# A change to a kernel

A Trainium2 kernel in raw Bass. Each change is traced through the code before it is run; then its result is given, and at the end why.

## The inputs

From the reference program:

~~~python
kernel_name = 'mk_audio_tower_d1_tok_audfeat768_r4_5dee88'
~~~

The reference program's inputs, by name, type and shape:

~~~text
x: float32 [64, 90, 250]
L0_tok_W: float32 [192, 1440]
L0_tok_b: float32 [192]
L0_attn_W_qkv: float32 [192, 576]
L0_attn_b_qkv: float32 [576]
L0_ffn_norm_scale: float32 [192]
L0_ffn_gate_w: float32 [16, 192]
L0_ffn_gate_b: float32 [16]
L0_ffn_mlp1_w: float32 [16, 768, 192]
L0_ffn_mlp1_b: float32 [16, 768]
L0_ffn_mlp2_w: float32 [16, 192, 384]
L0_ffn_mlp2_b: float32 [16, 192]
~~~

## The kernel

This version passes the check below. Parts that the changes do not touch are left out, as marked.

~~~python
from contextlib import ExitStack
import concourse.bass as bass
from concourse import mybir
F32 = mybir.dt.float32
F16 = mybir.dt.float16
I32 = mybir.dt.int32
U32 = mybir.dt.uint32
ALU = mybir.AluOpType
ACT = mybir.ActivationFunctionType
AX = mybir.AxisListType
CLIPS, CHANNELS, PATCH, SEQ = 64, 90, 16, 15
TOKENS = CLIPS * SEQ
TILES = 8
TT = TOKENS // TILES
FEAT = CHANNELS * PATCH
FC = 12
FK = FEAT // FC
H = 192
HC = 2
HK = H // HC
E, K, I = 16, 4, 384
IC = I // 128
SLOTS = 128
SLOT_BITS = 7
MT = TOKENS * K // SLOTS + E - 1
PAIRS = TILES * K
AHEAD = 2
EPS = 1e-5
LIMIT, ALPHA = 7.0, 1.702
SCALE = 1.0 / float(H) ** 0.5
OFF_CLIP = -1.0e30
ROW = H + E
W1E = HC * 2 * I
W2E = IC * H
RING = 3
FIRST = 3
POOL_HOTS = 9
def audio_tower_kernel(nc, x, tok_w, tok_b, qkv_w, qk_b, v_b, norm_scale, gate_w, gate_b,
                       w1, b1, w2, b2, out):
    ctx = ExitStack()
    with ctx:
        def sb(name, shape, dt=F32):
            return ctx.enter_context(nc.sbuf_tensor(name, shape, dt))
        def sem(name):
            return ctx.enter_context(nc.semaphore(name))
        t_rows = nc.dram_tensor("t_rows", (TOKENS, ROW), F32).ap()
        w1_sb = sb("w1_sb", [128, E * W1E])
        w2_sb = sb("w2_sb", [128, E * W2E])
        tokw = sb("tokw", [128, FC * H])
        tokw_sb = tokw[0:FK, :].rearrange("p (c n) -> p c n", c=FC)
        qkvw = sb("qkvw", [128, HC * 3 * H])
        qkvw_sb = qkvw[0:HK, :].rearrange("p (c n) -> p c n", c=HC)
        gatew_sb = sb("gatew_sb", [HK, HC, E])
        b2_sb = sb("b2_sb", [E, H])
        tokb_sb = sb("tokb_sb", [TT, H])
# ... lines 56 to 61 left out
        before = sb("before", [TT, SLOTS], F16)
        ones = sb("ones", [TT, SLOTS], F16)
        iota_e = sb("iota_e", [TT, E])
        iota_s = sb("iota_s", [TT, SLOTS], F16)
        iota_m = sb("iota_m", [128, MT])
        token_id = sb("token_id", [TT, TILES])
        pad_row = sb("pad_row", [SLOTS, 2])
        lower = sb("lower", [128, E, E])
        eps_sb = sb("eps_sb", [TT, 1])
        minus_half = sb("minus_half", [TT, 2])
        uc = sb("uc", [TT, 2, H])
# ... lines 73 to 89 left out
        int_sb = qk_all[:, 0:3 * 160].bitcast(I32).rearrange("p (a n) -> p a n", a=3)
# ... lines 91 to 94 left out
        psums = sb("psums", [TT, TILES])
        rsum = sb("rsum", [TT, TILES])
# ... lines 97 to 99 left out
        topi = sb("topi", [TT, TILES, 8], U32)
        topif = sb("topif", [TT, TILES, K])
        nh = TILES * K * E
        hot = tokw[0:TT, 0:nh].rearrange("p (i k e) -> p i k e", i=TILES, k=K)
        prod = tokw[0:TT, nh:2 * nh].rearrange("p (i k e) -> p i k e", i=TILES, k=K)
        mask = sb("mask", [TT, TILES, E], F16)
        dv = sb("dv", [TT, TILES, K])
        ev = sb("ev", [TT, TILES, K])
        es = sb("es", [TT, TILES])
        route = sb("route", [TT, TILES, K])
        comb = sb("comb", [TT, TILES, E])
        comb_prod = qkvw[0:TT, E * E:E * E + K * TILES * E].rearrange("p (k i e) -> p k i e", k=K, i=TILES)
        combT = sb("combT", [E, TILES, TT])
        cnt_c = sb("cnt_c", [E, 4])
        cnt_ci = sb("cnt_ci", [E, 2], I32)
        upto = sb("upto", [E, E])
        iota_c = sb("iota_c", [E, MT])
        ended = sb("ended", [E, MT], F16)
        cnt_i = sb("cnt_i", [128, E], I32)
        cnt_t = sb("cnt_t", [128, E], I32)
        base_prod = qkvw[:, 0:E * E].rearrange("p (e f) -> p e f", e=E)
        base = sb("base", [128, E])
        base_s = sb("base_s", [128, E])
        o = E * E + K * TILES * E
        pos_e = qkvw[0:TT, o:o + TILES * E].rearrange("p (i e) -> p i e", i=TILES)
        o += TILES * E
        pos = qkvw[0:TT, o:o + PAIRS]
        pos_i = qkvw[0:TT, o + PAIRS:o + 4 * PAIRS].bitcast(I32).rearrange("p (a c) -> p a c", a=3)
        pos_f = qkvw[0:TT, o + 4 * PAIRS:o + 6 * PAIRS].rearrange("p (a c) -> p a c", a=2)
        owner = sb("owner", [1, MT], I32)
        pad_now = sb("pad_now", [SLOTS, MT])
        get_row = sb("get_row", [SLOTS, MT], U32)
# ... lines 132 to 143 left out
        lo_hot = half[:, 0:nl].rearrange("p (c s) -> p c s", c=PAIRS)
        hi_val = half[:, nl:nl + 2 * nr].rearrange("p (c v m) -> p c v m", c=PAIRS, v=2)
        bank = [ctx.enter_context(nc.psum_tensor(f"bank{n}", [128, 512], F32)) for n in range(8)]
# ... lines 147 to 152 left out
        ps_o = bank[7][0:TT, 0:H]
        ps_tT = bank[1][0:HK, 0:HC * TT].rearrange("p (c t) -> p c t", c=HC)
        ps_gate = bank[1][0:TT, HC * TT:HC * TT + E]
        ps_cntc = bank[7][0:E, 0:1]
        ps_end = bank[7][0:E, 1:2]
        ps_owner = bank[7][0:1, 2:2 + MT]
        ps_rank = bank[4][0:TT, 0:TILES * E]
        ps_cnt = bank[5][0:128, 0:E]
        ps_rows = bank[6][0:SLOTS, 0:2 * MT]
        ps_cT = [bank[n][0:E, 0:4 * TT].rearrange("p (c t) -> p c t", c=4) for n in (0, 1)]
        ps_b2 = [bank[n][0:TT, 0:2 * H].rearrange("p (c t) -> p c t", c=2) for n in (4, 5, 2, 7)]
        ps_glu = bank[0][:, 0:I]
        ps_lin = bank[1][:, 0:I]
        ps_aT = bank[2][:, 0:IC * SLOTS].rearrange("p (c t) -> p c t", c=IC)
        ps_xT = bank[3][0:HK, 0:HC * SLOTS].rearrange("p (c t) -> p c t", c=HC)
        ps_y = bank[4][:, 0:H]
        s_x = [sem(f"s_x{c}") for c in range(RING)]
        s_first = [sem(f"s_first{n}") for n in range(FIRST)]
        s_small = sem("s_small")
        s_qkvw = sem("s_qkvw")
        s_w1 = sem("s_w1")
        s_w2 = sem("s_w2")
        N_SMALL = 7
        s_pool = sem("s_pool")
        s_const = sem("s_const")
        s_iotas = sem("s_iotas")
# ... lines 179 to 192 left out
        s_prob = sem("s_prob")
# ... lines 194 to 208 left out
        s_topi = sem("s_topi")
        s_rsum = sem("s_rsum")
        s_bn = sem("s_bn")
        s_dve = sem("s_dve")
        s_mask = sem("s_mask")
        s_rank = sem("s_rank")
# ... lines 215 to 219 left out
        s_cTc = sem("s_cTc")
        s_b2 = sem("s_b2")
        s_b2c = sem("s_b2c")
        s_cntc = sem("s_cntc")
        s_end = sem("s_end")
        s_ended = sem("s_ended")
        s_own = sem("s_own")
        s_owner = sem("s_owner")
        s_pos = sem("s_pos")
# ... lines 229 to 252 left out
        def wait(eng, s, value):
            if not isinstance(value, int) or value > 0:
                eng.wait_ge(s, value)
        def slot_steps(eng, step):
            whole = (MT - 2) // RING
            for c in range(RING + 1):
                step(0, c)
            with eng.Fori(1, whole) as g:
                for c in range(1, RING + 1):
                    step(g, c)
            for c in range(1, MT - RING * whole):
                step(whole, c)
        block = ctx.enter_context(nc.Block())
        @block.sync
        def _(sp):
            for n in range(FIRST):
                c = slice(n * FC // FIRST, (n + 1) * FC // FIRST)
                sp.dma_start(tokw_sb[:, c, :], tok_w[:, c, :]).then_inc(s_first[n], 16)
                sp.dma_start(x_ring[:, 0, c], x[0][:, c, :]).then_inc(s_first[n], 16)
            def load_expert(e):
                sp.dma_start(w1_sb[0:HK, e * W1E:(e + 1) * W1E], w1[e]).then_inc(s_w1, 16)
                sp.dma_start(w2_sb[:, e * W2E:(e + 1) * W2E], w2[e]).then_inc(s_w2, 16)
            for i in range(1, TILES):
                if i >= RING:
                    sp.wait_ge(s_emb, i - RING + 1)
                sp.dma_start(x_ring[:, i % RING], x[i]).then_inc(s_x[i % RING], 16)
                if i == 1:
                    sp.dma_start(tokb_sb[:, :], tok_b.broadcast_to([TT, H])).then_inc(s_small, 16)
                    sp.dma_start(vb_sb[:, :], v_b.broadcast_to([TT, H])).then_inc(s_small, 16)
                    sp.dma_start(nscale_sb[:, :], norm_scale.broadcast_to([TT, H])).then_inc(s_small, 16)
                    sp.dma_start(gateb_sb[:, :], gate_b.broadcast_to([TT, E])).then_inc(s_small, 16)
                    sp.dma_start(qkb_sb[:, :], qk_b).then_inc(s_small, 16)
                    sp.dma_start(gatew_sb[:, :, :], gate_w).then_inc(s_small, 16)
                    sp.dma_start(b2_sb[:, :], b2).then_inc(s_small, 16)
                    sp.dma_start(qkvw_sb[:, :, :], qkv_w).then_inc(s_qkvw, 16)
                if i == RING - 1:
                    sp.dma_start(w1_sb[HK:HK + 1, :].rearrange("p (e c n) -> p e c n", e=E, c=HC)[:, :, HC - 1, :],
                                 b1).then_inc(s_w1, 16)
                if i >= RING:
# ... lines 292 to 307 left out
        def _(pool):
            n = 0
            def link(ins):
                nonlocal n
                n += 1
                ins.then_inc(s_pool, 1)
                pool.wait_ge(s_pool, n)
# ... lines 315 to 324 left out
            g.affine_select(out=cm, in_=cm, compare_op=ALU.is_ge, fill=OFF_CLIP, base=SEQ - 1,
                            pattern=[[SEQ, TT // SEQ], [0, SEQ]], channel_multiplier=-1).then_inc(s_const, 1)
            g.memset(ones[:, :], 1.0).then_inc(s_const, 1)
            link(g.memset(before[:, :], 1.0))
            g.affine_select(out=before[:, :], in_=before[:, :], compare_op=ALU.is_ge, fill=0.0, base=-1,
                            pattern=[[1, SLOTS]], channel_multiplier=-1).then_inc(s_const, 1)
            link(g.memset(lower[:, :, :], 1.0))
            g.affine_select(out=lower[:, :, :], in_=lower[:, :, :], compare_op=ALU.is_ge, fill=0.0, base=-1,
                            pattern=[[1, E], [-1, E]], channel_multiplier=0).then_inc(s_const, 1)
            link(g.memset(upto[:, :], 1.0))
            g.affine_select(out=upto[:, :], in_=upto[:, :], compare_op=ALU.is_ge, fill=0.0, base=0,
                            pattern=[[1, E]], channel_multiplier=-1).then_inc(s_const, 1)
            pool.wait_ge(s_const, 6)
            g.memset(xT[HK:HK + 1, :, :], 1.0).then_inc(s_const, 1)
            pool.wait_ge(s_const, 7)
            g.iota(int_sb[:, 0, :], pattern=[[1, 160]], base=0, channel_multiplier=0).then_inc(s_iotas, 1)
            g.iota(int_sb[:, 1, 0:TILES], pattern=[[TT, TILES]], base=0, channel_multiplier=1).then_inc(s_iotas, 1)
            g.iota(int_sb[:, 2, 0:1], pattern=[[1, 1]], base=TOKENS, channel_multiplier=1).then_inc(s_iotas, 1)
            def root(i):
                pool.wait_ge(s_stat, i + 1)
                link(g.tensor_tensor(var_eps[:, i:i + 1], mv[:, i, 1:2], eps_sb[:, :], ALU.add))
                g.tensor_tensor(rstd[:, i:i + 1], var_eps[:, i:i + 1], minus_half[:, 0:1], ALU.pow).then_inc(s_rstd, 1)
            def v_bias(i):
                pool.wait_ge(s_hn, i + 1)
                g.tensor_tensor(h[:, i, :], h[:, i, :], vb_sb[:, :], ALU.add).then_inc(s_vb, 1)
            def root2(i):
                pool.wait_ge(s_stat2, i + 1)
                g.tensor_scalar(var2[:, i, 0:1], mv2[:, i, 1:2], 1.0, EPS, ALU.mult, ALU.add)
                link(g.tensor_scalar(var2[:, i, 1:2], mv2[:, i, 1:2], 1.0 + EPS, EPS * EPS, ALU.mult, ALU.add))
                g.tensor_tensor(rstd2[:, i, :], var2[:, i, :], minus_half[:, :], ALU.pow).then_inc(s_rstd2, 1)
            def add_norm2(i):
                pool.wait_ge(s_rstd2, i + 1)
                link(g.tensor_scalar(ln2[:, i, :], h[:, i, :], mv2[:, i, 0:1], rstd2[:, i, 0:1],
                                     ALU.subtract, ALU.mult))
                pool.wait_ge(s_u, i + 1)
                g.tensor_tensor(h[:, i, :], h[:, i, :], ln2[:, i, :], ALU.add).then_inc(s_base, 1)
# ... lines 361 to 364 left out
            for i in range(TILES + 2):
                if i >= 2:
                    root2(i - 2)
                if i + AHEAD < TILES:
                    root(i + AHEAD)
                if i >= 2:
                    add_norm2(i - 2)
                if i + AHEAD < TILES:
                    v_bias(i + AHEAD)
            pool.wait_ge(s_route, 1)
            for k in range(K):
                ins = g.tensor_tensor(comb_prod[:, k], hot[:, :, k, :],
                                      route[:, :, k].unsqueeze(2).to_broadcast([TT, TILES, E]), ALU.mult)
            link(ins)
            link(g.tensor_tensor(comb_prod[:, 0:2], comb_prod[:, 0:2], comb_prod[:, 2:4], ALU.add))
            g.tensor_tensor(comb[:, :, :], comb_prod[:, 0], comb_prod[:, 1], ALU.add).then_inc(s_comb, 1)
            pool.wait_ge(s_pos, 1)
            for c in range(PAIRS - POOL_HOTS, PAIRS):
                g.tensor_scalar(lo_hot[:, c, :], iota_s[:, :], pos_f[:, 0, c:c + 1], None,
                                ALU.is_equal).then_inc(s_hot_pool, 1)
            def gather(m, slot):
                g.indirect_dma_start(out=xg[slot], out_offset=None, in_=t_rows,
                                     in_offset=bass.IndirectOffsetOnAxis(ap=get_row[:, m:m + 1], axis=0),
                                     ).then_inc(s_got[slot], 16)
# ... lines 389 to 414 left out
        def _(act):
# ... lines 416 to 472 left out
            def copy_aT(j):
                act.wait_ge(s_aT, j + 1)
                wait(act, s_y, j)
                a.copy(aT[:, :, :], ps_aT).then_inc(s_aTc, 1)
# ... lines 477 to 480 left out
                a.activation(ysb[slot], ps_y, ACT.Copy, scale=weight[:, slot:slot + 1]).then_inc(s_yc, 1)
            copy_xT(0, 0)
            def step(gi, c):
                j = RING * gi + c
                first = isinstance(j, int) and j == 0
                if not first:
                    copy_aT(j - 1)
                act.wait_ge(s_gluc, j + 1)
                wait(act, s_gs, j)
                a.activation(sig, glu, ACT.Sigmoid, scale=ALPHA).then_inc(s_sig, 1)
                if not (isinstance(j, int) and j == MT - 1):
                    copy_xT(j + 1, (c + 1) % RING)
                if not first:
                    copy_y(j - 1, (c - 1) % RING)
# ... lines 495 to 498 left out
        def _(dve):
            d = nc.vector
            n = 0
            def link(ins):
                nonlocal n
                n += 1
                ins.then_inc(s_dve, 1)
                dve.wait_ge(s_dve, n)
            dve.wait_ge(s_iotas, 3)
            d.tensor_copy(iota_e[:, :], int_sb[0:TT, 0, 0:E])
            d.tensor_copy(iota_s[:, :], int_sb[0:TT, 0, 0:SLOTS])
            d.tensor_copy(iota_m[:, :], int_sb[:, 0, 0:MT])
            d.tensor_copy(token_id[:, :], int_sb[0:TT, 1, 0:TILES])
            d.tensor_copy(iota_c[:, :], int_sb[0:E, 0, 0:MT])
            link(d.tensor_copy(pad_row[:, 0:1], int_sb[:, 2, 0:1]))
            d.tensor_scalar(pad_row[:, 1:2], pad_row[:, 0:1], -1.0, None, ALU.mult)
            dve.wait_ge(s_small, 16 * N_SMALL)
            def embed(i):
                dve.wait_ge(s_emb, i + 1)
                d.tensor_tensor(h[:, i, :], ps_emb, tokb_sb[:, :], ALU.add).then_inc(s_h, 1)
                dve.wait_ge(s_h, i + 1)
                link(d.bn_stats(bn[:, i, :], h[:, i, :]))
                d.bn_aggr(mv[:, i, :], bn[:, i, :]).then_inc(s_stat, 1)
            def normalise(i):
                dve.wait_ge(s_rstd, i + 1)
                d.tensor_scalar(hn[:, i, :], h[:, i, :], mv[:, i, 0:1], rstd[:, i:i + 1],
                                ALU.subtract, ALU.mult).then_inc(s_hn, 1)
# ... lines 526 to 535 left out
            def copy_qk(i):
# ... lines 537 to 539 left out
                d.tensor_tensor(qk[:, i % 2], ps_qk, qkb_sb[:, :].unsqueeze(2).to_broadcast([HK, 4, TT]),
                                ALU.add).then_inc(s_qkc, 1)
            def residual_and_pick(i, j):
                if i == TILES - 1:
                    dve.wait_ge(s_prob, i + 1)
                    d.reciprocal(rsum[:, i:i + 1], psums[:, i:i + 1]).then_inc(s_rsum, 1)
                if i < TILES:
                    dve.wait_ge(s_rsum, i + 1)
                    dve.wait_ge(s_vb, i + 1)
                    dve.wait_ge(s_o, i + 1)
                    d.scalar_tensor_tensor(out=h[:, i, :], in0=ps_o, scalar=rsum[:, i:i + 1], in1=h[:, i, :],
                                           op0=ALU.mult, op1=ALU.add).then_inc(s_h2, 1)
                if j >= 0:
                    dve.wait_ge(s_gate, j + 1)
                    d.tensor_tensor(logits[:, j, :], ps_gate, gateb_sb[:, :], ALU.add).then_inc(s_logit, 1)
                if i < TILES:
                    dve.wait_ge(s_h2, i + 1)
                    d.bn_stats(bn[:, i, :], h[:, i, :]).then_inc(s_bn, 1)
                if j >= 0:
                    dve.wait_ge(s_logit, j + 1)
                    d.max(top[:, j, :], logits[:, j, :]).then_inc(s_top, 1)
                if i < TILES:
                    dve.wait_ge(s_bn, i + 1)
                    d.bn_aggr(mv2[:, i, :], bn[:, i, :]).then_inc(s_stat2, 1)
                if j >= 0:
                    dve.wait_ge(s_top, j + 1)
                    d.max_index(topi[:, j, :], top[:, j, :], logits[:, j, :]).then_inc(s_topi, 1)
                if i < TILES:
                    dve.wait_ge(s_stat2, i + 1)
                    if i >= 2:
                        dve.wait_ge(s_t, i - 1)
                    d.scalar_tensor_tensor(out=uc[:, i % 2, :], in0=h[:, i, :], scalar=mv2[:, i, 0:1],
                                           in1=nscale_sb[:, :], op0=ALU.subtract, op1=ALU.mult).then_inc(s_u, 1)
            def normalise2(i):
                dve.wait_ge(s_rstd2, i + 1)
                dve.wait_ge(s_u, i + 1)
                d.tensor_scalar(hn[:, i, :], uc[:, i % 2, :], rstd2[:, i, 1:2], None, ALU.mult).then_inc(s_t, 1)
            for i in range(AHEAD):
                embed(i)
                normalise(i)
            dve.wait_ge(s_const, 2)
            for i in range(TILES + 4):
                if 1 <= i <= TILES:
                    scores(i - 1)
                if i >= 2:
                    residual_and_pick(i - 2, i - 4)
                if i + AHEAD < TILES:
                    embed(i + AHEAD)
                if 2 <= i < TILES + 2:
                    normalise2(i - 2)
                if i < TILES:
                    copy_qk(i)
                if i + AHEAD < TILES:
                    normalise(i + AHEAD)
            dve.wait_ge(s_topi, TILES)
            d.tensor_tensor(dv[:, :, :], top[:, :, 0:K], top[:, :, 0:1].to_broadcast([TT, TILES, K]),
                            ALU.subtract).then_inc(s_dv, 1)
            link(d.tensor_copy(topif[:, :, :], topi[:, :, 0:K]))
            hot3 = tokw[0:TT, 0:nh].rearrange("p (c e) -> p c e", e=E)
            prod3 = tokw[0:TT, nh:2 * nh].rearrange("p (c e) -> p c e", e=E)
            link(d.tensor_tensor(hot3, topif[:, :, :].rearrange("p i k -> p (i k)").unsqueeze(2)
                                 .to_broadcast([TT, PAIRS, E]),
                                 iota_e[:, :].unsqueeze(1).to_broadcast([TT, PAIRS, E]), ALU.is_equal))
            with nc.allow_low_precision("counts of 0 and 1 are exact"):
                d.tensor_reduce(mask[:, :, :], hot[:, :, :, :].rearrange("p i k e -> p i e k"), AX.X,
                                ALU.add).then_inc(s_mask, 1)
            dve.wait_ge(s_ev, 1)
            link(d.tensor_reduce(es[:, :], ev[:, :, :], AX.X, ALU.add))
            link(d.reciprocal(es[:, :], es[:, :]))
            d.tensor_tensor(route[:, :, :], ev[:, :, :], es[:, :].unsqueeze(2).to_broadcast([TT, TILES, K]),
                            ALU.mult).then_inc(s_route, 1)
            dve.wait_ge(s_rank, 2)
            d.tensor_scalar(cnt_ci[:, 0:1], ps_cntc, float(SLOTS - 1), None, ALU.add)
            link(d.tensor_scalar(cnt_i[:, :], ps_cnt, float(SLOTS - 1), None, ALU.add))
            d.tensor_scalar(cnt_ci[:, 1:2], cnt_ci[:, 0:1], SLOT_BITS, None, ALU.arith_shift_right)
            link(d.tensor_scalar(cnt_t[:, :], cnt_i[:, :], SLOT_BITS, None, ALU.arith_shift_right))
            d.tensor_copy(cnt_c[:, 0:1], cnt_ci[:, 1:2]).then_inc(s_cntc, 1)
            link(d.tensor_tensor(base_prod[:, :, :], lower[:, :, :],
                                 cnt_t[:, :].unsqueeze(1).to_broadcast([128, E, E]), ALU.mult))
            link(d.tensor_reduce(base[:, :], base_prod[:, :, :], AX.X, ALU.add))
            link(d.tensor_scalar(base_s[:, :], base[:, :], float(SLOTS), None, ALU.mult))
            dve.wait_ge(s_rank, 3)
            link(d.tensor_tensor(pos_e[:, :, :], ps_rank.rearrange("p (i e) -> p i e", e=E),
                                 base_s[0:TT, :].unsqueeze(1).to_broadcast([TT, TILES, E]), ALU.add))
            link(d.tensor_tensor(prod, hot, pos_e[:, :, :].unsqueeze(2).to_broadcast([TT, TILES, K, E]), ALU.mult))
            link(d.tensor_reduce(pos, prod3, AX.X, ALU.add))
            link(d.tensor_copy(pos_i[:, 0, :], pos))
            d.tensor_scalar(pos_i[:, 1, :], pos_i[:, 0, :], SLOTS - 1, None, ALU.bitwise_and)
            link(d.tensor_scalar(pos_i[:, 2, :], pos_i[:, 0, :], SLOT_BITS, None, ALU.arith_shift_right))
            d.tensor_copy(pos_f[:, :, :], pos_i[:, 1:3, :]).then_inc(s_pos, 1)
            dve.wait_ge(s_pos, 1)
            d.tensor_tensor(hi_val[:, :, 1, :], pos_f[:, 1, :].unsqueeze(2).to_broadcast([TT, PAIRS, MT]),
                            iota_m[0:TT, :].unsqueeze(1).to_broadcast([TT, PAIRS, MT]),
                            ALU.is_equal).then_inc(s_hi, 1)
            dve.wait_ge(s_end, 1)
            link(d.tensor_copy(cnt_c[:, 1:2], ps_end))
            d.tensor_scalar(ended[:, :], iota_c[:, :], cnt_c[:, 1:2], None, ALU.is_ge).then_inc(s_ended, 1)
            for c in range(PAIRS - POOL_HOTS):
                d.tensor_scalar(lo_hot[:, c, :], iota_s[:, :], pos_f[:, 0, c:c + 1], None,
                                ALU.is_equal).then_inc(s_hot, 1)
            dve.wait_ge(s_own, 1)
            d.tensor_scalar(owner[:, :], ps_owner, float(E - 1), None, ALU.min).then_inc(s_owner, 1)
            dve.wait_ge(s_rows, 1)
            d.tensor_copy(get_row[:, :], ps_rows[:, 0:MT]).then_inc(s_table, 1)
            link(d.tensor_scalar(pad_now[:, :], ps_rows[:, MT:2 * MT], pad_row[:, 1:2], pad_row[:, 0:1],
                                 ALU.mult, ALU.add))
            d.tensor_tensor(put_row[:, :], pad_now[:, :], ps_rows[:, 0:MT], ALU.add).then_inc(s_table, 1)
            dve.wait_ge(s_base, TILES)
            for q in range(4):
                dve.wait_ge(s_b2, q + 1)
                d.tensor_tensor(h[:, 2 * q:2 * q + 2, :], h[:, 2 * q:2 * q + 2, :], ps_b2[q],
                                ALU.add).then_inc(s_b2c, 1)
            def step(gi, c):
                j = RING * gi + c
                dve.wait_ge(s_glu, j + 1)
                wait(dve, s_gs, j)
                d.tensor_scalar(glu, ps_glu, LIMIT, None, ALU.min).then_inc(s_gluc, 1)
                dve.wait_ge(s_sig, j + 1)
                wait(dve, s_a, j)
                d.tensor_tensor(gs, glu, sig, ALU.mult).then_inc(s_gs, 1)
                dve.wait_ge(s_lin, j + 1)
                d.tensor_scalar(lin, ps_lin, LIMIT, -LIMIT, ALU.min, ALU.max).then_inc(s_linc, 1)
                dve.wait_ge(s_linc, j + 1)
                dve.wait_ge(s_gs, j + 1)
                wait(dve, s_aT, j)
                d.scalar_tensor_tensor(out=act_a, in0=lin, scalar=1.0, in1=gs,
                                       op0=ALU.add, op1=ALU.mult).then_inc(s_a, 1)
            slot_steps(dve, step)
        @block.tensor
        def _(pe):
            t = nc.tensor
            def turn_h(i):
                pe.wait_ge(s_hn, i + 1)
                if i >= 1:
                    pe.wait_ge(s_hTc, i)
                for c in range(HC):
                    ins = t.transpose(ps_hT[:, c, :], hn[:, i, c * HK:(c + 1) * HK], ident[0:TT, 0:TT])
                ins.then_inc(s_hT, 1)
            def embed(i):
                if i >= 1:
                    pe.wait_ge(s_x[i % RING], 16 * (i // RING + (i % RING > 0)))
                    pe.wait_ge(s_h, i)
                for c in range(FC):
                    if i == 0 and c * FIRST % FC == 0:
                        pe.wait_ge(s_first[c * FIRST // FC], 32)
                    ins = t.matmul(ps_emb, x_ring[:, i % RING, c, :], tokw_sb[:, c, :],
                                   start=(c == 0), stop=(c == FC - 1))
                ins.then_inc(s_emb, 1)
# ... lines 688 to 731 left out
            def gate(i):
                pe.wait_ge(s_tTc, i + 1)
                for c in range(HC):
                    ins = t.matmul(ps_gate, tT[:, i % 2, c, :], gatew_sb[:, c, :],
                                   start=(c == 0), stop=(c == HC - 1))
                ins.then_inc(s_gate, 1)
# ... lines 738 to 758 left out
                    turn_h(i + 1)
                if i >= 3:
                    gate(i - 3)
            pe.wait_ge(s_mask, 1)
            m2 = mask[:, :, :].rearrange("p i e -> p (i e)")
            for i in range(TILES):
                ins = t.matmul(ps_cnt, ones[:, :], mask[:, i, :], start=(i == 0), stop=(i == TILES - 1))
            ins.then_inc(s_rank, 1)
            for i in range(TILES):
                ins = t.matmul(ps_cntc, mask[:, i, :], ones[:, 0:1], start=(i == 0), stop=(i == TILES - 1))
            ins.then_inc(s_rank, 1)
            ins = t.matmul(ps_rank, before[:, 0:TT], m2, start=True, stop=False)
            for s in range(1, TILES):
                ins = t.matmul(ps_rank[:, s * E:TILES * E], ones[:, 0:TT], m2[:, 0:(TILES - s) * E],
                               start=False, stop=(s == TILES - 1))
            ins.then_inc(s_rank, 1)
            pe.wait_ge(s_cntc, 1)
            t.matmul(ps_end, upto[:, :], cnt_c[:, 0:1], start=True, stop=True).then_inc(s_end, 1)
            pe.wait_ge(s_comb, 1)
            pe.wait_ge(s_logit, TILES)
            for n in range(2):
                for i in range(4):
                    ins = t.transpose(ps_cT[n][:, i, :], comb[:, 4 * n + i, :], ident[0:TT, 0:TT])
                ins.then_inc(s_cT, 1)
            pe.wait_ge(s_ended, 1)
            t.matmul(ps_owner, ones[0:E, 0:1], ended[:, :], start=True, stop=True).then_inc(s_own, 1)
            for c in range(PAIRS):
                if c < PAIRS - POOL_HOTS:
                    pe.wait_ge(s_hot, c + 1)
                else:
                    pe.wait_ge(s_hot_pool, c + 1 - (PAIRS - POOL_HOTS))
                pe.wait_ge(s_hi_val, c // K + 1)
                ins = t.matmul(ps_rows, lo_hot[:, c, :], hi_val[:, c, :, :],
                               start=(c == 0), stop=(c == PAIRS - 1))
            ins.then_inc(s_rows, 1)
            pe.wait_ge(s_owner, 1)
            pe.wait_ge(s_pos, 1)
            for q in range(4):
                pe.wait_ge(s_cTc, q // 2 + 1)
                for i in range(2):
                    ins = t.matmul(ps_b2[q][:, i, :], combT[:, 2 * q + i, :], b2_sb[:, :],
                                   start=True, stop=True)
                ins.then_inc(s_b2, 1)
            pe.wait_ge(s_w1, 16 * (E + 1))
            pe.wait_ge(s_w2, 16 * E)
            def turn_x(slot, uses):
                pe.wait_ge(s_got[slot], 16 * uses)
                for c in range(HC):
                    ins = t.transpose(ps_xT[:, c, :], xg[slot][:, c * HK:(c + 1) * HK], ident[:, :])
                ins.then_inc(s_xT, 1)
            def expert(j):
                return pe.value_load(owner[0:1, bass.ds(j, 1) if not isinstance(j, int) else slice(j, j + 1)],
                                     min_val=0, max_val=E - 1)
# ... lines 812 to 824 left out
            def down(e, j):
                pe.wait_ge(s_aTc, j + 1)
                wait(pe, s_yc, j)
                for c in range(IC):
                    ins = t.matmul(ps_y, aT[:, c, :], w2_sb[:, bass.ds(e * W2E + c * H, H)],
                                   start=(c == 0), stop=(c == IC - 1))
                ins.then_inc(s_y, 1)
            def step(gi, c):
                j = RING * gi + c
                first = isinstance(j, int) and j == 0
                last = isinstance(j, int) and j == MT - 1
                e = expert(j)
                pe.wait_ge(s_xTc, j + 1)
                wait(pe, s_gluc, j)
                up(e, 0, ps_glu).then_inc(s_glu, 1)
                if not first:
                    if isinstance(j, int) and j == 1:
                        pe.wait_ge(s_b2c, 4)
                    turn_a(j - 1)
                wait(pe, s_linc, j)
                up(e, 1, ps_lin).then_inc(s_lin, 1)
                if not last:
                    turn_x((c + 1) % RING, gi + (c + 1) // RING + 1)
                if not first:
                    down(expert(j - 1), j - 1)
            turn_x(0, 1)
            slot_steps(pe, step)
            turn_a(MT - 1)
            down(expert(MT - 1), MT - 1)
def kernel(**inputs):
# ... lines 855 to 880 left out
    args = [nc.dram_tensor(k, v.shape, mybir.dt.from_np(v.dtype), kind="ExternalInput").ap()
            for k, v in arrays.items()]
    out = nc.dram_tensor("out", (TOKENS + SLOTS, H), F32, kind="ExternalOutput").ap()
# ... lines 884 to 887 left out
~~~

## The check

Each version is built for the chip and then run in the instruction-level simulator with its race detector on. The run must end, and the outputs must be finite and agree with the reference within bounds. A version can fail by a data race, a semaphore race, a deadlock, NaN or inf, wrong values, a read of memory that it has not written, or a refusal by the build. The simulator fills memory that was never written with NaN and refuses most reads of bytes that still belong to an earlier tile.

## Change 1, to the kernel above

~~~diff
--- before.py
+++ after.py
@@ -33,7 +33,9 @@
 W1E = HC * 2 * I
 W2E = IC * H
 RING = 3
-FIRST = 3
+UNROLL = 2 * RING
+FIRST = (0, 2, 6, FC)
+EARLY = TILES - 2
 POOL_HOTS = 9
 def audio_tower_kernel(nc, x, tok_w, tok_b, qkv_w, qk_b, v_b, norm_scale, gate_w, gate_b,
                        w1, b1, w2, b2, out):
@@ -63,10 +65,9 @@
         ones = sb("ones", [TT, SLOTS], F16)
         iota_e = sb("iota_e", [TT, E])
         iota_s = sb("iota_s", [TT, SLOTS], F16)
-        iota_m = sb("iota_m", [128, MT])
         token_id = sb("token_id", [TT, TILES])
         pad_row = sb("pad_row", [SLOTS, 2])
-        lower = sb("lower", [128, E, E])
+        lower = sb("lower", [E, TILES, E], F16)
         eps_sb = sb("eps_sb", [TT, 1])
         minus_half = sb("minus_half", [TT, 2])
         uc = sb("uc", [TT, 2, H])
@@ -102,30 +103,26 @@
         nh = TILES * K * E
         hot = tokw[0:TT, 0:nh].rearrange("p (i k e) -> p i k e", i=TILES, k=K)
         prod = tokw[0:TT, nh:2 * nh].rearrange("p (i k e) -> p i k e", i=TILES, k=K)
+        hot3 = tokw[0:TT, 0:nh].rearrange("p (c e) -> p c e", e=E)
+        prod3 = tokw[0:TT, nh:2 * nh].rearrange("p (c e) -> p c e", e=E)
         mask = sb("mask", [TT, TILES, E], F16)
         dv = sb("dv", [TT, TILES, K])
         ev = sb("ev", [TT, TILES, K])
         es = sb("es", [TT, TILES])
         route = sb("route", [TT, TILES, K])
         comb = sb("comb", [TT, TILES, E])
-        comb_prod = qkvw[0:TT, E * E:E * E + K * TILES * E].rearrange("p (k i e) -> p k i e", k=K, i=TILES)
+        comb_prod = qkvw[0:TT, 0:K * TILES * E].rearrange("p (k i e) -> p k i e", k=K, i=TILES)
         combT = sb("combT", [E, TILES, TT])
-        cnt_c = sb("cnt_c", [E, 4])
-        cnt_ci = sb("cnt_ci", [E, 2], I32)
-        upto = sb("upto", [E, E])
+        cnt_i = sb("cnt_i", [E, 2, TT], I32)
+        cnt_t = sb("cnt_t", [E, TT], F16)
+        cnt_c = sb("cnt_c", [E, 1])
+        upto = sb("upto", [E, E], F16)
         iota_c = sb("iota_c", [E, MT])
         ended = sb("ended", [E, MT], F16)
-        cnt_i = sb("cnt_i", [128, E], I32)
-        cnt_t = sb("cnt_t", [128, E], I32)
-        base_prod = qkvw[:, 0:E * E].rearrange("p (e f) -> p e f", e=E)
-        base = sb("base", [128, E])
-        base_s = sb("base_s", [128, E])
-        o = E * E + K * TILES * E
-        pos_e = qkvw[0:TT, o:o + TILES * E].rearrange("p (i e) -> p i e", i=TILES)
-        o += TILES * E
-        pos = qkvw[0:TT, o:o + PAIRS]
-        pos_i = qkvw[0:TT, o + PAIRS:o + 4 * PAIRS].bitcast(I32).rearrange("p (a c) -> p a c", a=3)
-        pos_f = qkvw[0:TT, o + 4 * PAIRS:o + 6 * PAIRS].rearrange("p (a c) -> p a c", a=2)
+        o = K * TILES * E
+        pos_i = qkvw[0:TT, o:o + 3 * PAIRS].bitcast(I32).rearrange("p (a c) -> p a c", a=3)
+        pos_lo = qkvw[0:TT, o + 3 * PAIRS:o + 4 * PAIRS]
+        pos_hi = qkvw[0:TT, o + 4 * PAIRS:o + 5 * PAIRS].bitcast(F16)[:, 0:PAIRS]
         owner = sb("owner", [1, MT], I32)
         pad_now = sb("pad_now", [SLOTS, MT])
         get_row = sb("get_row", [SLOTS, MT], U32)
@@ -153,26 +150,26 @@
         ps_o = bank[7][0:TT, 0:H]
         ps_tT = bank[1][0:HK, 0:HC * TT].rearrange("p (c t) -> p c t", c=HC)
         ps_gate = bank[1][0:TT, HC * TT:HC * TT + E]
-        ps_cntc = bank[7][0:E, 0:1]
-        ps_end = bank[7][0:E, 1:2]
-        ps_owner = bank[7][0:1, 2:2 + MT]
+        ps_end = bank[7][0:E, 0:1]
+        ps_owner = bank[7][0:1, 1:1 + MT]
         ps_rank = bank[4][0:TT, 0:TILES * E]
-        ps_cnt = bank[5][0:128, 0:E]
+        ps_cnt = bank[5][0:E, 0:TT]
         ps_rows = bank[6][0:SLOTS, 0:2 * MT]
         ps_cT = [bank[n][0:E, 0:4 * TT].rearrange("p (c t) -> p c t", c=4) for n in (0, 1)]
-        ps_b2 = [bank[n][0:TT, 0:2 * H].rearrange("p (c t) -> p c t", c=2) for n in (4, 5, 2, 7)]
+        ps_b2 = [bank[n][0:TT, 0:2 * H].rearrange("p (c t) -> p c t", c=2) for n in (3, 2, 4, 5)]
         ps_glu = bank[0][:, 0:I]
         ps_lin = bank[1][:, 0:I]
         ps_aT = bank[2][:, 0:IC * SLOTS].rearrange("p (c t) -> p c t", c=IC)
         ps_xT = bank[3][0:HK, 0:HC * SLOTS].rearrange("p (c t) -> p c t", c=HC)
         ps_y = bank[4][:, 0:H]
         s_x = [sem(f"s_x{c}") for c in range(RING)]
-        s_first = [sem(f"s_first{n}") for n in range(FIRST)]
+        s_first = [sem(f"s_first{n}") for n in range(len(FIRST) - 1)]
         s_small = sem("s_small")
         s_qkvw = sem("s_qkvw")
         s_w1 = sem("s_w1")
         s_w2 = sem("s_w2")
-        N_SMALL = 7
+        N_SMALL = 6
+        s_tokb = sem("s_tokb")
         s_pool = sem("s_pool")
         s_const = sem("s_const")
         s_iotas = sem("s_iotas")
@@ -221,6 +218,7 @@
         s_b2 = sem("s_b2")
         s_b2c = sem("s_b2c")
         s_cntc = sem("s_cntc")
+        s_cnt = sem("s_cnt")
         s_end = sem("s_end")
         s_ended = sem("s_ended")
         s_own = sem("s_own")
@@ -254,19 +252,19 @@
             if not isinstance(value, int) or value > 0:
                 eng.wait_ge(s, value)
         def slot_steps(eng, step):
-            whole = (MT - 2) // RING
-            for c in range(RING + 1):
+            whole = (MT - 2) // UNROLL
+            for c in range(UNROLL + 1):
                 step(0, c)
             with eng.Fori(1, whole) as g:
-                for c in range(1, RING + 1):
+                for c in range(1, UNROLL + 1):
                     step(g, c)
-            for c in range(1, MT - RING * whole):
+            for c in range(1, MT - UNROLL * whole):
                 step(whole, c)
         block = ctx.enter_context(nc.Block())
         @block.sync
         def _(sp):
-            for n in range(FIRST):
-                c = slice(n * FC // FIRST, (n + 1) * FC // FIRST)
+            for n in range(len(FIRST) - 1):
+                c = slice(FIRST[n], FIRST[n + 1])
                 sp.dma_start(tokw_sb[:, c, :], tok_w[:, c, :]).then_inc(s_first[n], 16)
                 sp.dma_start(x_ring[:, 0, c], x[0][:, c, :]).then_inc(s_first[n], 16)
             def load_expert(e):
@@ -277,7 +275,8 @@
                     sp.wait_ge(s_emb, i - RING + 1)
                 sp.dma_start(x_ring[:, i % RING], x[i]).then_inc(s_x[i % RING], 16)
                 if i == 1:
-                    sp.dma_start(tokb_sb[:, :], tok_b.broadcast_to([TT, H])).then_inc(s_small, 16)
+                    sp.dma_start(tokb_sb[:, :], tok_b.broadcast_to([TT, H])).then_inc(s_tokb, 16)
+                if i == RING - 1:
                     sp.dma_start(vb_sb[:, :], v_b.broadcast_to([TT, H])).then_inc(s_small, 16)
                     sp.dma_start(nscale_sb[:, :], norm_scale.broadcast_to([TT, H])).then_inc(s_small, 16)
                     sp.dma_start(gateb_sb[:, :], gate_b.broadcast_to([TT, E])).then_inc(s_small, 16)
@@ -285,7 +284,6 @@
                     sp.dma_start(gatew_sb[:, :, :], gate_w).then_inc(s_small, 16)
                     sp.dma_start(b2_sb[:, :], b2).then_inc(s_small, 16)
                     sp.dma_start(qkvw_sb[:, :, :], qkv_w).then_inc(s_qkvw, 16)
-                if i == RING - 1:
                     sp.dma_start(w1_sb[HK:HK + 1, :].rearrange("p (e c n) -> p e c n", e=E, c=HC)[:, :, HC - 1, :],
                                  b1).then_inc(s_w1, 16)
                 if i >= RING:
@@ -328,9 +326,9 @@
             link(g.memset(before[:, :], 1.0))
             g.affine_select(out=before[:, :], in_=before[:, :], compare_op=ALU.is_ge, fill=0.0, base=-1,
                             pattern=[[1, SLOTS]], channel_multiplier=-1).then_inc(s_const, 1)
-            link(g.memset(lower[:, :, :], 1.0))
+            link(g.memset(lower[:, :, :], float(SLOTS)))
             g.affine_select(out=lower[:, :, :], in_=lower[:, :, :], compare_op=ALU.is_ge, fill=0.0, base=-1,
-                            pattern=[[1, E], [-1, E]], channel_multiplier=0).then_inc(s_const, 1)
+                            pattern=[[0, TILES], [1, E]], channel_multiplier=-1).then_inc(s_const, 1)
             link(g.memset(upto[:, :], 1.0))
             g.affine_select(out=upto[:, :], in_=upto[:, :], compare_op=ALU.is_ge, fill=0.0, base=0,
                             pattern=[[1, E]], channel_multiplier=-1).then_inc(s_const, 1)
@@ -367,10 +365,12 @@
                     root2(i - 2)
                 if i + AHEAD < TILES:
                     root(i + AHEAD)
-                if i >= 2:
+                if 2 <= i < TILES:
                     add_norm2(i - 2)
                 if i + AHEAD < TILES:
                     v_bias(i + AHEAD)
+            for i in range(TILES - 2, TILES):
+                add_norm2(i)
             pool.wait_ge(s_route, 1)
             for k in range(K):
                 ins = g.tensor_tensor(comb_prod[:, k], hot[:, :, k, :],
@@ -380,7 +380,7 @@
             g.tensor_tensor(comb[:, :, :], comb_prod[:, 0], comb_prod[:, 1], ALU.add).then_inc(s_comb, 1)
             pool.wait_ge(s_pos, 1)
             for c in range(PAIRS - POOL_HOTS, PAIRS):
-                g.tensor_scalar(lo_hot[:, c, :], iota_s[:, :], pos_f[:, 0, c:c + 1], None,
+                g.tensor_scalar(lo_hot[:, c, :], iota_s[:, :], pos_lo[:, c:c + 1], None,
                                 ALU.is_equal).then_inc(s_hot_pool, 1)
             def gather(m, slot):
                 g.indirect_dma_start(out=xg[slot], out_offset=None, in_=t_rows,
@@ -481,7 +481,7 @@
                 a.activation(ysb[slot], ps_y, ACT.Copy, scale=weight[:, slot:slot + 1]).then_inc(s_yc, 1)
             copy_xT(0, 0)
             def step(gi, c):
-                j = RING * gi + c
+                j = UNROLL * gi + c
                 first = isinstance(j, int) and j == 0
                 if not first:
                     copy_aT(j - 1)
@@ -507,12 +507,11 @@
             dve.wait_ge(s_iotas, 3)
             d.tensor_copy(iota_e[:, :], int_sb[0:TT, 0, 0:E])
             d.tensor_copy(iota_s[:, :], int_sb[0:TT, 0, 0:SLOTS])
-            d.tensor_copy(iota_m[:, :], int_sb[:, 0, 0:MT])
             d.tensor_copy(token_id[:, :], int_sb[0:TT, 1, 0:TILES])
             d.tensor_copy(iota_c[:, :], int_sb[0:E, 0, 0:MT])
             link(d.tensor_copy(pad_row[:, 0:1], int_sb[:, 2, 0:1]))
             d.tensor_scalar(pad_row[:, 1:2], pad_row[:, 0:1], -1.0, None, ALU.mult)
-            dve.wait_ge(s_small, 16 * N_SMALL)
+            dve.wait_ge(s_tokb, 16)
             def embed(i):
                 dve.wait_ge(s_emb, i + 1)
                 d.tensor_tensor(h[:, i, :], ps_emb, tokb_sb[:, :], ALU.add).then_inc(s_h, 1)
@@ -540,9 +539,6 @@
                 d.tensor_tensor(qk[:, i % 2], ps_qk, qkb_sb[:, :].unsqueeze(2).to_broadcast([HK, 4, TT]),
                                 ALU.add).then_inc(s_qkc, 1)
             def residual_and_pick(i, j):
-                if i == TILES - 1:
-                    dve.wait_ge(s_prob, i + 1)
-                    d.reciprocal(rsum[:, i:i + 1], psums[:, i:i + 1]).then_inc(s_rsum, 1)
                 if i < TILES:
                     dve.wait_ge(s_rsum, i + 1)
                     dve.wait_ge(s_vb, i + 1)
@@ -577,7 +573,17 @@
             for i in range(AHEAD):
                 embed(i)
                 normalise(i)
+            def hots(lo, hi):
+                c = slice(K * lo, K * hi)
+                link(d.tensor_copy(topif[:, lo:hi, :], topi[:, lo:hi, 0:K]))
+                link(d.tensor_tensor(hot3[:, c], topif[:, lo:hi, :].rearrange("p i k -> p (i k)").unsqueeze(2)
+                                     .to_broadcast([TT, K * (hi - lo), E]),
+                                     iota_e[:, :].unsqueeze(1).to_broadcast([TT, K * (hi - lo), E]), ALU.is_equal))
+                with nc.allow_low_precision("counts of 0 and 1 are exact"):
+                    d.tensor_reduce(mask[:, lo:hi, :], hot[:, lo:hi, :, :].rearrange("p i k e -> p i e k"), AX.X,
+                                    ALU.add).then_inc(s_mask, 1)
             dve.wait_ge(s_const, 2)
+            dve.wait_ge(s_small, 16 * N_SMALL)
             for i in range(TILES + 4):
                 if 1 <= i <= TILES:
                     scores(i - 1)
@@ -585,6 +591,12 @@
                     residual_and_pick(i - 2, i - 4)
                 if i + AHEAD < TILES:
                     embed(i + AHEAD)
+                if i == TILES:
+                    dve.wait_ge(s_prob, TILES)
+                    d.reciprocal(rsum[:, i - 1:i], psums[:, i - 1:i]).then_inc(s_rsum, 1)
+                if i == TILES + 1:
+                    dve.wait_ge(s_topi, EARLY)
+                    hots(0, EARLY)
                 if 2 <= i < TILES + 2:
                     normalise2(i - 2)
                 if i < TILES:
@@ -594,48 +606,33 @@
             dve.wait_ge(s_topi, TILES)
             d.tensor_tensor(dv[:, :, :], top[:, :, 0:K], top[:, :, 0:1].to_broadcast([TT, TILES, K]),
                             ALU.subtract).then_inc(s_dv, 1)
-            link(d.tensor_copy(topif[:, :, :], topi[:, :, 0:K]))
-            hot3 = tokw[0:TT, 0:nh].rearrange("p (c e) -> p c e", e=E)
-            prod3 = tokw[0:TT, nh:2 * nh].rearrange("p (c e) -> p c e", e=E)
-            link(d.tensor_tensor(hot3, topif[:, :, :].rearrange("p i k -> p (i k)").unsqueeze(2)
-                                 .to_broadcast([TT, PAIRS, E]),
-                                 iota_e[:, :].unsqueeze(1).to_broadcast([TT, PAIRS, E]), ALU.is_equal))
-            with nc.allow_low_precision("counts of 0 and 1 are exact"):
-                d.tensor_reduce(mask[:, :, :], hot[:, :, :, :].rearrange("p i k e -> p i e k"), AX.X,
-                                ALU.add).then_inc(s_mask, 1)
+            hots(EARLY, TILES)
             dve.wait_ge(s_ev, 1)
             link(d.tensor_reduce(es[:, :], ev[:, :, :], AX.X, ALU.add))
             link(d.reciprocal(es[:, :], es[:, :]))
             d.tensor_tensor(route[:, :, :], ev[:, :, :], es[:, :].unsqueeze(2).to_broadcast([TT, TILES, K]),
                             ALU.mult).then_inc(s_route, 1)
-            dve.wait_ge(s_rank, 2)
-            d.tensor_scalar(cnt_ci[:, 0:1], ps_cntc, float(SLOTS - 1), None, ALU.add)
-            link(d.tensor_scalar(cnt_i[:, :], ps_cnt, float(SLOTS - 1), None, ALU.add))
-            d.tensor_scalar(cnt_ci[:, 1:2], cnt_ci[:, 0:1], SLOT_BITS, None, ALU.arith_shift_right)
-            link(d.tensor_scalar(cnt_t[:, :], cnt_i[:, :], SLOT_BITS, None, ALU.arith_shift_right))
-            d.tensor_copy(cnt_c[:, 0:1], cnt_ci[:, 1:2]).then_inc(s_cntc, 1)
-            link(d.tensor_tensor(base_prod[:, :, :], lower[:, :, :],
-                                 cnt_t[:, :].unsqueeze(1).to_broadcast([128, E, E]), ALU.mult))
-            link(d.tensor_reduce(base[:, :], base_prod[:, :, :], AX.X, ALU.add))
-            link(d.tensor_scalar(base_s[:, :], base[:, :], float(SLOTS), None, ALU.mult))
-            dve.wait_ge(s_rank, 3)
-            link(d.tensor_tensor(pos_e[:, :, :], ps_rank.rearrange("p (i e) -> p i e", e=E),
-                                 base_s[0:TT, :].unsqueeze(1).to_broadcast([TT, TILES, E]), ALU.add))
-            link(d.tensor_tensor(prod, hot, pos_e[:, :, :].unsqueeze(2).to_broadcast([TT, TILES, K, E]), ALU.mult))
-            link(d.tensor_reduce(pos, prod3, AX.X, ALU.add))
-            link(d.tensor_copy(pos_i[:, 0, :], pos))
+            dve.wait_ge(s_cnt, 1)
+            link(d.tensor_scalar(cnt_i[:, 0, :], ps_cnt, float(SLOTS - 1), None, ALU.add))
+            link(d.tensor_scalar(cnt_i[:, 1, :], cnt_i[:, 0, :], SLOT_BITS, None, ALU.arith_shift_right))
+            d.tensor_copy(cnt_t[:, :], cnt_i[:, 1, :]).then_inc(s_cntc, 1)
+            dve.wait_ge(s_rank, 1)
+            link(d.tensor_tensor(prod, hot, ps_rank.rearrange("p (i e) -> p i e", e=E).unsqueeze(2)
+                                 .to_broadcast([TT, TILES, K, E]), ALU.mult))
+            with nc.allow_low_precision("whole numbers"):
+                link(d.tensor_reduce(pos_i[:, 0, :], prod3, AX.X, ALU.add))
             d.tensor_scalar(pos_i[:, 1, :], pos_i[:, 0, :], SLOTS - 1, None, ALU.bitwise_and)
             link(d.tensor_scalar(pos_i[:, 2, :], pos_i[:, 0, :], SLOT_BITS, None, ALU.arith_shift_right))
-            d.tensor_copy(pos_f[:, :, :], pos_i[:, 1:3, :]).then_inc(s_pos, 1)
-            dve.wait_ge(s_pos, 1)
-            d.tensor_tensor(hi_val[:, :, 1, :], pos_f[:, 1, :].unsqueeze(2).to_broadcast([TT, PAIRS, MT]),
-                            iota_m[0:TT, :].unsqueeze(1).to_broadcast([TT, PAIRS, MT]),
+            d.tensor_copy(pos_lo, pos_i[:, 1, :]).then_inc(s_pos, 1)
+            link(d.tensor_copy(pos_hi, pos_i[:, 2, :]))
+            d.tensor_tensor(hi_val[:, :, 1, :], pos_hi.unsqueeze(2).to_broadcast([TT, PAIRS, MT]),
+                            iota_s[:, 0:MT].unsqueeze(1).to_broadcast([TT, PAIRS, MT]),
                             ALU.is_equal).then_inc(s_hi, 1)
             dve.wait_ge(s_end, 1)
-            link(d.tensor_copy(cnt_c[:, 1:2], ps_end))
-            d.tensor_scalar(ended[:, :], iota_c[:, :], cnt_c[:, 1:2], None, ALU.is_ge).then_inc(s_ended, 1)
+            link(d.tensor_copy(cnt_c[:, :], ps_end))
+            d.tensor_scalar(ended[:, :], iota_c[:, :], cnt_c[:, 0:1], None, ALU.is_ge).then_inc(s_ended, 1)
             for c in range(PAIRS - POOL_HOTS):
-                d.tensor_scalar(lo_hot[:, c, :], iota_s[:, :], pos_f[:, 0, c:c + 1], None,
+                d.tensor_scalar(lo_hot[:, c, :], iota_s[:, :], pos_lo[:, c:c + 1], None,
                                 ALU.is_equal).then_inc(s_hot, 1)
             dve.wait_ge(s_own, 1)
             d.tensor_scalar(owner[:, :], ps_owner, float(E - 1), None, ALU.min).then_inc(s_owner, 1)
@@ -650,7 +647,7 @@
                 d.tensor_tensor(h[:, 2 * q:2 * q + 2, :], h[:, 2 * q:2 * q + 2, :], ps_b2[q],
                                 ALU.add).then_inc(s_b2c, 1)
             def step(gi, c):
-                j = RING * gi + c
+                j = UNROLL * gi + c
                 dve.wait_ge(s_glu, j + 1)
                 wait(dve, s_gs, j)
                 d.tensor_scalar(glu, ps_glu, LIMIT, None, ALU.min).then_inc(s_gluc, 1)
@@ -680,8 +677,8 @@
                     pe.wait_ge(s_x[i % RING], 16 * (i // RING + (i % RING > 0)))
                     pe.wait_ge(s_h, i)
                 for c in range(FC):
-                    if i == 0 and c * FIRST % FC == 0:
-                        pe.wait_ge(s_first[c * FIRST // FC], 32)
+                    if i == 0 and c in FIRST:
+                        pe.wait_ge(s_first[FIRST.index(c)], 32)
                     ins = t.matmul(ps_emb, x_ring[:, i % RING, c, :], tokw_sb[:, c, :],
                                    start=(c == 0), stop=(c == FC - 1))
                 ins.then_inc(s_emb, 1)
@@ -759,27 +756,33 @@
                     turn_h(i + 1)
                 if i >= 3:
                     gate(i - 3)
-            pe.wait_ge(s_mask, 1)
+            pe.wait_ge(s_mask, 2)
+            for i in range(TILES):
+                ins = t.matmul(ps_cnt, mask[:, i, :], ones[:, 0:TT], start=(i == 0), stop=(i == TILES - 1))
+            ins.then_inc(s_cnt, 1)
             m2 = mask[:, :, :].rearrange("p i e -> p (i e)")
-            for i in range(TILES):
-                ins = t.matmul(ps_cnt, ones[:, :], mask[:, i, :], start=(i == 0), stop=(i == TILES - 1))
-            ins.then_inc(s_rank, 1)
-            for i in range(TILES):
-                ins = t.matmul(ps_cntc, mask[:, i, :], ones[:, 0:1], start=(i == 0), stop=(i == TILES - 1))
-            ins.then_inc(s_rank, 1)
-            ins = t.matmul(ps_rank, before[:, 0:TT], m2, start=True, stop=False)
+            t.matmul(ps_rank, before[:, 0:TT], m2, start=True, stop=False)
             for s in range(1, TILES):
-                ins = t.matmul(ps_rank[:, s * E:TILES * E], ones[:, 0:TT], m2[:, 0:(TILES - s) * E],
-                               start=False, stop=(s == TILES - 1))
-            ins.then_inc(s_rank, 1)
+                t.matmul(ps_rank[:, s * E:TILES * E], ones[:, 0:TT], m2[:, 0:(TILES - s) * E],
+                         start=False, stop=False)
             pe.wait_ge(s_cntc, 1)
-            t.matmul(ps_end, upto[:, :], cnt_c[:, 0:1], start=True, stop=True).then_inc(s_end, 1)
+            t.matmul(ps_rank, cnt_t[:, :], lower[:, :, :].rearrange("p i e -> p (i e)"),
+                     start=False, stop=True).then_inc(s_rank, 1)
+            t.matmul(ps_end, upto[:, :], cnt_t[:, 0:1], start=True, stop=True).then_inc(s_end, 1)
             pe.wait_ge(s_comb, 1)
             pe.wait_ge(s_logit, TILES)
             for n in range(2):
                 for i in range(4):
                     ins = t.transpose(ps_cT[n][:, i, :], comb[:, 4 * n + i, :], ident[0:TT, 0:TT])
                 ins.then_inc(s_cT, 1)
+            def bias2(q):
+                pe.wait_ge(s_cTc, q // 2 + 1)
+                for i in range(2):
+                    ins = t.matmul(ps_b2[q][:, i, :], combT[:, 2 * q + i, :], b2_sb[:, :],
+                                   start=True, stop=True)
+                ins.then_inc(s_b2, 1)
+            bias2(0)
+            bias2(1)
             pe.wait_ge(s_ended, 1)
             t.matmul(ps_owner, ones[0:E, 0:1], ended[:, :], start=True, stop=True).then_inc(s_own, 1)
             for c in range(PAIRS):
@@ -791,14 +794,9 @@
                 ins = t.matmul(ps_rows, lo_hot[:, c, :], hi_val[:, c, :, :],
                                start=(c == 0), stop=(c == PAIRS - 1))
             ins.then_inc(s_rows, 1)
-            pe.wait_ge(s_owner, 1)
             pe.wait_ge(s_pos, 1)
-            for q in range(4):
-                pe.wait_ge(s_cTc, q // 2 + 1)
-                for i in range(2):
-                    ins = t.matmul(ps_b2[q][:, i, :], combT[:, 2 * q + i, :], b2_sb[:, :],
-                                   start=True, stop=True)
-                ins.then_inc(s_b2, 1)
+            bias2(2)
+            bias2(3)
             pe.wait_ge(s_w1, 16 * (E + 1))
             pe.wait_ge(s_w2, 16 * E)
             def turn_x(slot, uses):
@@ -830,7 +828,7 @@
                                    start=(c == 0), stop=(c == IC - 1))
                 ins.then_inc(s_y, 1)
             def step(gi, c):
-                j = RING * gi + c
+                j = UNROLL * gi + c
                 first = isinstance(j, int) and j == 0
                 last = isinstance(j, int) and j == MT - 1
                 e = expert(j)
@@ -844,9 +842,10 @@
                 wait(pe, s_linc, j)
                 up(e, 1, ps_lin).then_inc(s_lin, 1)
                 if not last:
-                    turn_x((c + 1) % RING, gi + (c + 1) // RING + 1)
+                    turn_x((c + 1) % RING, UNROLL // RING * gi + (c + 1) // RING + 1)
                 if not first:
                     down(expert(j - 1), j - 1)
+            pe.wait_ge(s_b2c, 1)
             turn_x(0, 1)
             slot_steps(pe, step)
             turn_a(MT - 1)
~~~

### Trace

1. The diff, in order.
 - Constants: `UNROLL` = 6, `FIRST` = (0,2,6,12), `EARLY` = 6.
 - Buffers: `iota_m` goes; `lower` becomes [16,8,16] F16; `cnt_i`, `cnt_t`, `cnt_c` and `upto` are reshaped; `pos_i`, `pos_lo`, `pos_hi` and `comb_prod` move inside `qkvw`.
 - PSUM: `ps_end` and `ps_owner` shift in bank 7; `ps_cnt` is [16,120] in bank 5; `ps_b2` uses banks 3,2,4,5.
 - Semaphores: `s_tokb` and `s_cnt` are new; `N_SMALL` = 6.
 - SP: uneven first pieces; small loads move to i = 2.
 - Pool: `lower` fill and pattern; last two `add_norm2` deferred; `pos_lo` operand.
 - DVE: `s_small` wait moved later; last reciprocal moved; `hots` split in two; position arithmetic rewritten.
 - PE: base added by a matmul into `ps_rank`; `bias2` split; `s_owner` wait removed; `s_b2c` wait added; `turn_x` count.

2. Does the unrolled loop cover every step? MT = 3840/128 + 15 = 45, and `whole` = 43//6 = 7. The prefix gives j = 0..6. g = 1 gives 7..12 and g = 6 gives 37..42. The tail `range(1, 3)` with gi = 7 gives 43, 44. Since 6 is a multiple of 3, `(c + 1) % RING` is still (j+1) mod 3. `turn_x` uses 2gi + (c+1)//3 + 1: j = 0 gives 1, j = 2 gives 2, j = 12 (gi = 1, c = 6) gives 5 = 13//3 + 1, and j = 43 gives 14 + 0 + 1 = 15 = 44//3 + 1. The printed steps agree. Pool's slot loop and the wait inside `copy_y` are left out.

3. First pieces: `c in FIRST` hits 0, 2, 6, indices 0, 1, 2, each with two loads and a wait of 32. The value 12 is never reached by `range(FC)`. The slices 0:2, 2:6 and 6:12 cover all 12 chunks.

4. Who loads `tokb_sb` before `embed(0)`? `dve.wait_ge(s_tokb, 16)` covers its only load. `nscale_sb`, `gateb_sb` and `qkb_sb` are read by DVE inside the main loop, after `dve.wait_ge(s_small, 16 * N_SMALL)`; the six loads count 96. SP issues them at i = 2, before its first `s_emb` wait at i = 3, so that wait blocks nothing. `gatew_sb` and `b2_sb` are read by PE after results from DVE's loop.

5. Is `vb_sb` ready for Pool? `v_bias(i)` waits `s_hn` i+1 and then adds `vb_sb`. Previously `s_hn` 1 implied `s_small`, because DVE waited first. Now `embed` and `normalise` for tiles 0 and 1 precede that wait, so DVE's own wait no longer makes `s_hn` 1 and 2 carry the load. For tiles 2 to 7, `normalise` is after the wait, so those are closed. The calls for tiles 0 and 1 lie in lines 361 to 364, which are left out, and whether a wait on `s_small` stands there is not visible. This point stays open: the printed body alone does not order the load before the first two adds.

6. Can the earlier reciprocal block? It now runs at i = 8, after `scores(7)` and `residual_and_pick(6, 4)`, and waits `s_prob` 8. `residual_and_pick(7, 5)` at i = 9 then waits `s_rsum` 8. The input for softmax 7 is already issued. `normalise2(6)` now follows this wait; a cycle would need ACT to copy tile 6's transpose before softmax 7, and ACT's order is left out. PE's printed `gate(i - 3)` puts gate 6 at iteration 9, which gives no sign of such an order.

7. `hots(0, 6)` at i = 9: pick j = 5 was issued just before in that iteration, so `s_topi` reaches 6. It writes `tokw` columns 0:384; PE's last read of `tokw` as weights ended with `s_emb` 8, awaited by DVE in `embed(7)` at i = 5. The second call fills columns 384:512 after `s_topi` 8. Both parts of `mask` increment `s_mask`, and PE waits for 2. Each half links `topif` and `hot3` before the next read.

8. Pool's order: i = 8 runs `root2(6)`, i = 9 runs `root2(7)`, then `add_norm2(6)` and `(7)`. `s_base` still reaches 8 before DVE's wait, and `s_route` is waited later, so Pool gains no cycle.

9. Counts: `mask[:, i, :]` as lhsT with `ones[:, 0:TT]` gives [16,120], every column holding an expert's total. DVE adds 127, shifts by 7 with links, and writes F16 `cnt_t`. `lower[p, i, e]` keeps 128 where e - p - 1 >= 0, so `cnt_t` times `lower` is 128 times the tiles of earlier experts. Both are F16 with 16 contraction rows and small whole numbers. `upto` keeps e >= p, the inclusive sum for `ps_end`.

10. Does the late matmul accumulate? The `before` matmul starts all 128 columns of bank 4; the later ones use start=False. Pausing on `s_cntc` leaves bank 4 alone, as DVE reads bank 5 then. The Trainium skill's PSUM page says a matmul without the first flag adds where the written bit is set, and no other start falls in that bank until `bias2(2)`. `s_rank` is on the last matmul, so DVE's wait for 1 suffices.

11. Positions: `prod` takes one PSUM and one SBUF input. The reduction to I32 is inside `allow_low_precision`, and its values are whole numbers. `qkvw` ranges: `comb_prod` 0:512, `pos_i` 512:608, `pos_lo` 608:640, `pos_hi` 640:656 as 32 F16 values; the row has 1152. `pos_lo` bears `s_pos`, which Pool awaits; DVE's own later read comes after the link on the following `pos_hi` copy. `iota_s[:, 0:MT]` is initialised up to 128.

12. Banks for `ps_b2`: q = 0 and 1 write banks 3 and 2 after all logits and the first `s_cTc`. Bank 3 is reused by `turn_x(0, 1)` behind `pe.wait_ge(s_b2c, 1)`; bank 2 by `turn_a(0)` and bank 4 by `down` behind `s_b2c` 4. Writes of q = 2 and 3 to banks 4 and 5 follow `s_pos`, after DVE has read `ps_rank` and `ps_cnt`. DVE reaches the q = 0 add after `s_rows`, which PE finishes before its new wait, so no cycle.

13. Does dropping `s_owner` expose `value_load(owner)`? DVE issues `owner`, later passes a link, and only then does the q = 0 add that raises `s_b2c`. The Trainium skill's TensorE page calls DVE strict FIFO, and the intervening link on a later DVE operation is awaited. PE's `s_b2c` wait precedes `expert(0)`, so the read is covered.

14. Weighing: loop arithmetic, rank accumulation, aliases and bank reuse all close. The riskiest new access is `vb_sb` in the first two `v_bias` calls; its closing line, if any, is among the four left out, so a data race is the first rival. Behind it stands a possible cycle at `s_prob`. No printed line proves either fault. The forecast is a narrow pass; the riskiest access with a visible closing line is `turn_x(0, 1)` into bank 3, closed by `pe.wait_ge(s_b2c, 1)`.

Verdict before the run: it passes the check (chance of passing: 58 in 100).

### Result

The version passed the check.

## Why change 1 passed

A near version failed with a data race:

~~~text
PsumBankConflict: PSUM bank conflict (core 0): PE WRITE(bank7) and the earlier DVE READ(bank7) both use PSUM bank 7, partitions 0-31, and nothing orders them: the earlier instruction is DVE instruction #155 and engine PE is only synchronized with DVE instructions through #147.
Prior Instruction I-1745 : DVE TensorCopy wait:S[s_end]>=1 out=[dt.float32@cnt_c_set:[[1, 16], [1, 1]]] in=[dt.float32@bank7_set:[[512, 16], [1, 1]]]  update:S[s_dve]++1
[cut]
~~~

From that version to this one:

~~~diff
--- before.py
+++ after.py
@@ -157,6 +157,5 @@
         ps_rows = bank[6][0:SLOTS, 0:2 * MT]
         ps_cT = [bank[n][0:E, 0:4 * TT].rearrange("p (c t) -> p c t", c=4) for n in (0, 1)]
-        ps_b2 = [bank[n][0:TT, o:o + 2 * H].rearrange("p (c t) -> p c t", c=2)
-                 for n, o in ((2, 0), (7, 128), (4, 0), (5, 0))]
+        ps_b2 = [bank[n][0:TT, 0:2 * H].rearrange("p (c t) -> p c t", c=2) for n in (3, 2, 4, 5)]
         ps_glu = bank[0][:, 0:I]
         ps_lin = bank[1][:, 0:I]
@@ -847,4 +846,5 @@
                 if not first:
                     down(expert(j - 1), j - 1)
+            pe.wait_ge(s_b2c, 1)
             turn_x(0, 1)
             slot_steps(pe, step)
~~~

The place most easily broken is the early `bias2(0)` and `bias2(1)`, which PE issues before `pe.wait_ge(s_ended, 1)`. At that point DVE may still be running `link(d.tensor_copy(cnt_c[:, :], ps_end))` on bank 7.

The near version put q = 1 in bank 7 at column 128. The message names exactly that copy, waiting on `s_end`, as the earlier read that nothing orders before PE's write. Different columns do not help: the Trainium skill's PSUM page says two engines collide by bank and 32-partition quadrant. In the kernel before the change q = 3 used bank 7, but only after `pe.wait_ge(s_owner, 1)`, which follows DVE's reads.

This version's `for n in (3, 2, 4, 5)` keeps all of `ps_b2` out of bank 7. After `ps_end`, the only printed write there is `ps_owner`, behind the wait on `s_ended`, and DVE raises that after the linked copy.

Bank 3 is then needed by `turn_x(0, 1)`, whose `ps_xT` would overwrite q = 0 while DVE still reads it. `pe.wait_ge(s_b2c, 1)` makes PE wait for that add. Bank 2's next printed write target, `ps_aT`, belongs to `turn_a`, called at j = 1 after `pe.wait_ge(s_b2c, 4)`.

On a chip. No chip run of this version is shown, and a pass in the simulator leaves that open.

The trace in hindsight. The forecast was right. Step 12 decided it: it put q = 0 and 1 in banks 3 and 2 and closed bank 3 with `pe.wait_ge(s_b2c, 1)`. It did not examine the early bias against the `ps_end` read in bank 7, the hazard the near version met. One detail of step 1 is false, without effect on the forecast: `upto` is not reshaped, only its dtype changes to F16. Step 5 rested on the left-out Pool lines and step 6 on ACT's left-out order; the simulator reported neither a race on `vb_sb` nor a deadlock at `s_prob`, which settles both for the check only. Step 12 also leaned on left-out lines for the earlier users of banks 2 and 3.

To carry over. When a matmul is moved ahead of a wait, check every read by another engine in its target PSUM bank and quadrant, not only its own columns; when its bank changes, check the next writer of the new bank too.
